# A change to a kernel

A Trainium2 kernel in raw Bass. Each change is traced through the code before it is run; then its result is given, and at the end why.

## The inputs

From the reference program:

~~~python
kernel_name = 'mk_xattn_ffn_d1_seqx_r8_817af8'
~~~

The reference program's inputs, by name, type and shape:

~~~text
x: float32 [8, 256, 128]
ctx_1024: float32 [8, 256, 128]
L0_xattn_Wi_w: float32 [8, 384]
L0_xattn_Wi_b: float32 [8]
L0_xattn_Wf_w: float32 [8, 384]
L0_xattn_Wf_b: float32 [8]
L0_xattn_gn_w: float32 [128]
L0_xattn_gn_b: float32 [128]
L0_ffn_router_w: float32 [128, 8]
L0_ffn_w1: float32 [8, 128, 128]
L0_ffn_w2: float32 [8, 128, 128]
L0_ffn_shared_gate_up: float32 [128, 256]
L0_ffn_shared_down: float32 [128, 128]
L0_ffn_shared_gate_w: float32 [128, 1]
~~~

## The kernel

This version passes the check below. Parts that the changes do not touch are left out, as marked.

~~~python
import numpy as np
from contextlib import ExitStack
import concourse.bass as bass
from concourse import mybir
B, S, D = 8, 256, 128
H, HD = 8, 16
E = 8
P = 128
C = 64
NT = B * S // P
TPB = S // P
NC = S // C
VW = HD + 1
HW = H * VW
BH = B * H
GRP = 4
NG = NT // GRP
HB = B // 2
HR = HB * H
EPS = 1e-5
NEG = -1e30
K_ID = 0
K_TRI = K_ID + P
K_IOTA = K_TRI + C
K_ONE = K_IOTA + E
K_HALF = K_ONE + 1
K_MASK = K_HALF + TPB * H
K_COLS = K_MASK + HW
def xattn_moe(nc, x_d, ctx_d, wi_d, wf_d, bi_d, bf_d, gnw_d, gnb_d, router_d, gate_d, w1_d, w2_d, gu_d,
              down_d, const_d, sel_d, m_scratch, out_d):
    f32, f16, u32 = mybir.dt.float32, mybir.dt.float16, mybir.dt.uint32
    ALU, ACT, AX = mybir.AluOpType, mybir.ActivationFunctionType, mybir.AxisListType
    ctx = ExitStack()
    with ctx:
        def sb(name, shape, dt=f32):
            return ctx.enter_context(nc.sbuf_tensor(name, shape, dt))
        def sem(name):
            return ctx.enter_context(nc.semaphore(name))
        const = sb("const", [P, K_COLS])
        sel = sb("sel", [64, E + 1, P], f16)
# ... lines 41 to 53 left out
        bi = sb("bi", [BH, 1])
# ... lines 55 to 71 left out
        csum = sb("csum", [BH, S])
        gg = sb("gg", [BH, S])
        mm = sb("mm", [BH, S])
# ... lines 75 to 79 left out
        tok = sb("tok", [P, 10, B, H])
        T_G, T_EM, T_WQ, T_WK = 0, 2, 4, 6
        qblk = sb("qblk", [P, 2, 2, H, S], f16)
        mb = sb("mb", [P, 2, TPB, H, C])
        dd = sb("dd", [P, 2, TPB, H, C])
        ct = sb("ct", [P, 2, TPB, H, C])
        ct2 = sb("ct2", [P, 2, 2, TPB, H, C], f16)
# ... lines 87 to 120 left out
        yT = sb("yT", [P, S])
        ob = sb("ob", [P, 2, TPB, D])
        ident = const[:, K_ID:K_ID + P]
        tri = const[:, K_TRI:K_TRI + C]
        iota = const[:, K_IOTA:K_IOTA + E]
        mask = const[:, K_MASK:K_MASK + HW]
        one = const[:, K_ONE:K_ONE + 1]
        neghalf = const[:, K_HALF:K_HALF + TPB * H]
        bank = [ctx.enter_context(nc.psum_tensor(f"bank{i}", [P, 512], f32)) for i in range(8)]
        pS = bank[0:2]
# ... lines 131 to 134 left out
        consts_in, gatew_in, gn_in, ffn_in = sem("consts_in"), sem("gatew_in"), sem("gn_in"), sem("ffn_in")
        x_in = [sem(f"x_in{g}") for g in range(NG)]
        ctx_in = [sem(f"ctx_in{g}") for g in range(NG)]
        m_out, m_in, q_in, out_done = sem("m_out"), [sem("m_in0"), sem("m_in1")], \
            [sem("q_in0"), sem("q_in1")], [sem("out_done0"), sem("out_done1")]
        zeros_set, ones_set = sem("zeros_set"), sem("ones_set")
        var1_ready, rstd1_ready, q_ready = sem("var1_ready"), sem("rstd1_ready"), sem("q_ready")
        qT_done, kT_done, qT_hi, kT_hi, qT_lo, kT_lo = (sem(n) for n in (
            "qT_done", "kT_done", "qT_hi", "kT_hi", "qT_lo", "kT_lo"))
        qT_copied = sem("qT_copied")
        v_hi, v_lo = sem("v_hi"), sem("v_lo")
# ... lines 146 to 148 left out
        m_ready, negR_ready, md_ready, fac_ready = sem("m_ready"), sem("negR_ready"), sem("md_ready"), \
            sem("fac_ready")
        tokT_done, tok_ready = sem("tokT_done"), sem("tok_ready")
        w1_in, w1_hi, w1_lo = sem("w1_in"), sem("w1_hi"), sem("w1_lo")
        dve_chain, pool_chain = sem("dve_chain"), sem("pool_chain")
        expo0_ready = sem("expo0_ready")
        kw_ready, expo_ready, decay_ready, xg_ready = sem("kw_ready"), sem("expo_ready"), \
            sem("decay_ready"), sem("xg_ready")
        scores_done, ct_ready, ct_hi, ct_lo = sem("scores_done"), sem("ct_ready"), sem("ct_hi"), sem("ct_lo")
        state_done, cst_ready, intra_done, inter_done, y_ready = sem("state_done"), sem("cst_ready"), \
            sem("intra_done"), sem("inter_done"), sem("y_ready")
# ... lines 160 to 176 left out
        HSESS = E // 2 + 1
        block = ctx.enter_context(nc.Block())
        def store(sp, b):
            if b < B - 1:
                sp.wait_ge(ob_ready, b + 1)
            else:
                sp.wait_ge(last_ready, 1)
            sp.dma_start(o_v[:, b * TPB:(b + 1) * TPB, :], ob[:, b % 2]).then_inc(out_done[b % 2], 16)
        def normalise(dve, g):
            dve.wait_ge(rstd1_ready, g + 1)
            for t in range(g * GRP, (g + 1) * GRP):
                ins = nc.vector.tensor_scalar(q[:, t], xs[:, t], mv1[:, t, 0:1], rs1[:, t:t + 1],
                                              ALU.subtract, ALU.mult)
            ins.then_inc(q_ready, 1)
        def m_copy(eng, hf):
            r = slice(hf * HR, (hf + 1) * HR)
            eng.wait_ge(m_ready, hf + 1)
            eng.dma_start(m_scratch[:, r, :].rearrange("n r i -> r n i"),
                          mm[r, :].rearrange("r (n i) -> r n i", n=NC)).then_inc(m_out, 16)
        def m_rows(eng, b):
            if b >= 2:
                eng.wait_ge(decay_ready, b - 1)
            for half in range(2):
                src = m_scratch[half::2, b * H:(b + 1) * H, :].rearrange("(o t) h i -> o t (h i)", o=1)\
                    .to_broadcast([C, TPB, H * C])
                eng.dma_start(mb[half * C:(half + 1) * C, b % 2].rearrange("p t h i -> p t (h i)"),
                              src).then_inc(m_in[b % 2], 16)
        def mask_tile(eng, b, t):
            return eng.tensor_tensor(
                dd[:, b % 2, t], tri.rearrange("p (o i) -> p o i", o=1).to_broadcast([P, H, C]),
                tok[:, T_G + t, b, :].rearrange("p (h o) -> p h o", o=1).to_broadcast([P, H, C]), ALU.add)
        def minus_m(eng, k, ts):
            ddf = dd[:, k, ts].rearrange("p t h i -> p (t h i)")
            return eng.tensor_tensor(ddf, ddf, mb[:, k, ts].rearrange("p t h i -> p (t h i)"), ALU.subtract)
        def ct_low(eng, k):
            return eng.tensor_tensor(
                ct2[:, k, 1].rearrange("p t h i -> p (t h i)"), ct[:, k].rearrange("p t h i -> p (t h i)"),
                ct2[:, k, 0].rearrange("p t h i -> p (t h i)"), ALU.subtract)
        QBANK = (bank[0], bank[1], bank[5], bank[5])
        CBANK = (bank[2], bank[3], bank[2], bank[6])
        @block.sync
        def _(sp):
            def tiles(g):
                a = g * GRP
                sp.dma_start(xs[:, a:a + GRP, :], x_v[:, a:a + GRP, :]).then_inc(x_in[g], 16)
                sp.dma_start(cx[:, a:a + GRP, :], c_v[:, a:a + GRP, :]).then_inc(ctx_in[g], 16)
            tiles(0)
            sp.dma_start(const[:, :], const_d).then_inc(consts_in, 16)
            tiles(1)
            sp.dma_start(wg[0:H, :], wi_d).then_inc(gatew_in, 16)
            sp.dma_start(wg[H:2 * H, :], wf_d).then_inc(gatew_in, 16)
            sp.dma_start(bi[:, :], bi_d).then_inc(gatew_in, 16)
            sp.dma_start(bf[:, :], bf_d).then_inc(gatew_in, 16)
            tiles(2)
            tiles(3)
            sp.dma_start(gnw[:, :], gnw_d).then_inc(gn_in, 16)
            sp.dma_start(gnb[:, :], gnb_d).then_inc(gn_in, 16)
            def q_planes(b):
                g = b * TPB // GRP
                sp.wait_ge(zeros_set, 2)
                sp.wait_ge(qT_hi, g + 1)
                sp.wait_ge(qT_lo, g + 1)
                if b >= 2:
                    sp.wait_ge(scores_done, TPB * (b - 1))
                for h in range(H):
                    r = slice(h * HD, (h + 1) * HD)
                    sp.dma_start(qblk[r, b % 2, :, h, :], qT2[r, :, b * S:(b + 1) * S])\
                        .then_inc(q_in[b % 2], 16)
            q_planes(0)
            q_planes(1)
            sp.dma_start(w1[:, 0:E, :], w1_d.rearrange("e d f -> d e f")).then_inc(w1_in, 16)
            sp.dma_start(w1[:, E:E + 2, :], gu_d.rearrange("d (g f) -> d g f", g=2)).then_inc(w1_in, 16)
            sp.dma_start(w2[:, 0:E, :], w2_d.rearrange("e f d -> f e d")).then_inc(ffn_in, 16)
            sp.dma_start(w2[:, E, :], down_d).then_inc(ffn_in, 16)
            sp.dma_start(wr[:, 0:E], router_d).then_inc(ffn_in, 16)
            sp.dma_start(wr[:, E:E + 1], gate_d).then_inc(ffn_in, 16)
            sp.dma_start(sel[:, :, :], sel_d).then_inc(ffn_in, 16)
            for b in range(B):
                if b == 1:
                    m_copy(sp, 1)
                if b + 2 < B:
                    if b + 2 == HB:
                        sp.wait_ge(m_out, 32)
                    m_rows(sp, b + 2)
                    q_planes(b + 2)
                if b >= 2:
                    store(sp, b - 2)
            for b in range(B - 2, B):
                store(sp, b)
            for k in range(2):
                sp.wait_ge(out_done[k], 16 * (B // 2))
        @block.gpsimd
        def _(pool):
            G = nc.gpsimd
# ... lines 271 to 276 left out
            G.memset(qblk[:, 1].rearrange("p a h s -> p (a h s)").bitcast(f32), 0.0).then_inc(zeros_set, 1)
            pool.wait_ge(consts_in, 16)
            def inverse_root(g):
                pool.wait_ge(var1_ready, g + 1)
                s = slice(g * GRP, (g + 1) * GRP)
                G.tensor_tensor(rs1[:, s], ve1[:, s], neghalf[:, 0:GRP], ALU.pow).then_inc(rstd1_ready, 1)
            def values_low(g):
                pool.wait_ge(v_hi, g + 1)
                a = slice(g * GRP, (g + 1) * GRP)
                G.tensor_tensor(v2[:, 1, a, :, 0:HD], vc[:, a].rearrange("p t (h d) -> p t h d", h=H),
                                v2[:, 0, a, :, 0:HD], ALU.subtract).then_inc(v_lo, 1)
            def masked_g(b):
                if b >= 2:
                    pool.wait_ge(ct_ready, TPB * (b - 1))
                if b == HB:
                    pool.wait_ge(tok_ready, 2)
                for t in range(TPB if b >= 1 else 1):
                    ins = mask_tile(G, b, t)
                ins.then_inc(pool_chain, 1)
            def exponent(b):
                k = b % 2
                pool.wait_ge(pool_chain, b + 1)
                pool.wait_ge(m_in[k], 32 * (b // 2 + 1))
                minus_m(G, k, slice(0, TPB if b >= 1 else 1)).then_inc(expo_ready, 1)
            def weighted_values(b):
                k = b % 2
                pool.wait_ge(vc_ready, b * TPB // GRP + 1)
                if b >= 2:
                    pool.wait_ge(state_done, b - 1)
                for v in range(4):
                    a = b * TPB + (1 if v == 3 else 0)
                    G.tensor_tensor(
                        kw[:, k, v, :, 0:HD], vc[:, a].rearrange("p (h d) -> p h d", h=H),
                        tok[:, T_WK + v, b, :].rearrange("p (h o) -> p h o", o=1).to_broadcast([P, H, HD]),
                        ALU.mult)
                G.tensor_copy(kw[:, k, :, :, HD], tok[:, T_WK:T_WK + 4, b, :]).then_inc(kw_ready, 1)
            def residual_bias(b):
                if b >= 2:
                    pool.wait_ge(x2_ready, b - 1)
                for t in range(TPB):
                    ins = G.tensor_tensor(xg[:, b % 2, t], xs[:, b * TPB + t], gnb[:, :], ALU.add)
                ins.then_inc(xg_ready, 1)
            def times_weight(b):
                pool.wait_ge(y_ready, b + 1)
                if b >= 1:
                    pool.wait_ge(x2_ready, b)
                G.tensor_tensor(yw[:, :, :].rearrange("p t (h d) -> p t h d", h=H), y[:, :, :, 0:HD],
                                gnw[:, :].rearrange("p (o h d) -> p o h d", o=1, h=H)
                                .to_broadcast([P, TPB, H, HD]), ALU.mult).then_inc(yw_ready, 1)
            def head_root(b):
                pool.wait_ge(ve_ready, b + 1)
                G.tensor_tensor(rstd[:, :], ve[:, :], neghalf, ALU.pow).then_inc(rstd_ready, 1)
            def token_root(b):
                pool.wait_ge(ve2_ready, b + 1)
                G.tensor_tensor(rs2[:, :], ve2[:, :], neghalf[:, 0:TPB], ALU.pow).then_inc(rs2_ready, 1)
            def finish(b):
                pool.wait_ge(back_copied, b + 1)
                G.tensor_tensor(ob[:, b % 2], ob[:, b % 2], x2[:, b % 2], ALU.add).then_inc(ob_ready, 1)
            inverse_root(0)
            inverse_root(1)
            inverse_root(2)
            pool.wait_ge(gn_in, 32)
            residual_bias(0)
            pool.wait_ge(tok_ready, 1)
            masked_g(0)
            weighted_values(0)
            exponent(0)
            inverse_root(3)
            masked_g(1)
            values_low(0)
            exponent(1)
            weighted_values(1)
            pool.wait_ge(w1_hi, 1)
            G.tensor_tensor(w12[:, 1], w1[:, :, :], w12[:, 0], ALU.subtract).then_inc(w1_lo, 1)
            times_weight(0)
            head_root(0)
            residual_bias(1)
            token_root(0)
            masked_g(2)
            exponent(2)
            values_low(1)
            weighted_values(2)
            for b in range(1, B):
                if 1 < b < B - 2:
                    masked_g(b + 2)
                    exponent(b + 2)
                times_weight(b)
                if b + 1 < B:
                    residual_bias(b + 1)
                head_root(b)
                if b == 1:
                    masked_g(b + 2)
                    exponent(b + 2)
                if b >= 2:
                    finish(b - 2)
                if b + 2 < B:
                    weighted_values(b + 2)
                token_root(b)
                if b % 2 == 0 and b // 2 + 1 < NG:
                    values_low(b // 2 + 1)
            finish(B - 2)
        @block.scalar
        def _(act):
            A = nc.scalar
            A.preload_act_table_set("natural_log_exp_and_others")
            def values_high(g):
                act.wait_ge(vc_ready, g + 1)
                a = slice(g * GRP, (g + 1) * GRP)
                A.copy(v2[:, 0, a, :, 0:HD], vc[:, a].rearrange("p t (h d) -> p t h d", h=H))\
                    .then_inc(v_hi, 1)
            def ctx_high(g):
                s = slice(g * GRP * P, (g + 1) * GRP * P)
                act.wait_ge(kT_done, g + 1)
                A.copy(kT2[:, 0, s], CBANK[g][:, :]).then_inc(kT_hi, 1)
            def q_high(g):
                s = slice(g * GRP * P, (g + 1) * GRP * P)
                act.wait_ge(qT_done, g + 1)
                A.copy(qT2[:, 0, s], QBANK[g][:, :]).then_inc(qT_hi, 1)
            def q_copy(g):
                s = slice(g * GRP * P, (g + 1) * GRP * P)
                act.wait_ge(qT_lo, g + 1)
                A.copy(qT[:, s], QBANK[g][:, :]).then_inc(qT_copied, 1)
            def softplus(hf):
                r = slice(hf * HR, (hf + 1) * HR)
                act.wait_ge(gatew_in, 64)
                act.wait_ge(gateT_done, hf + 1)
                A.activation(absf[r, :], bank[6][r, S:2 * S], ACT.Abs, bias=bf[r, :]).then_inc(abs_ready, 1)
                act.wait_ge(abs_ready, hf + 1)
                A.activation(ef[r, :], absf[r, :], ACT.Exp, scale=-1.0).then_inc(act_chain, 1)
                act.wait_ge(act_chain, hf + 1)
                A.activation(lf[r, :], ef[r, :], ACT.Ln, bias=one[r, :]).then_inc(ln_ready, 1)
            def factors(hf):
                r = slice(hf * HR, (hf + 1) * HR)
                act.wait_ge(negR_ready, hf + 1)
                for n in range(NC - 1):
                    A.activation(wk[r, n, 0:(n + 1) * C], gg[r, 0:(n + 1) * C], ACT.Exp,
                                 bias=negR[r, n:n + 1])
                    A.activation(wq[r, (n + 1) * C:(n + 2) * C], mm[r, (n + 1) * C:(n + 2) * C],
                                 ACT.Exp, bias=mm[r, (n + 1) * C - 1:(n + 1) * C], scale=-1.0)
                act.wait_ge(md_ready, hf + 1)
                A.activation(em[r, :], md[r, :], ACT.Exp, scale=-1.0).then_inc(fac_ready, 1)
            def decay(b):
                act.wait_ge(expo_ready, b + 1)
                if b == 0:
                    act.wait_ge(expo0_ready, 1)
                f = dd[:, b % 2].rearrange("p t h i -> p (t h i)")
                A.activation(f, f, ACT.Exp).then_inc(decay_ready, 1)
            def ct_high(b):
                k = b % 2
                act.wait_ge(ct_ready, TPB * (b + 1))
                if b >= 2:
                    act.wait_ge(intra_done, TPB * (b - 1))
                A.copy(ct2[:, k, 0].rearrange("p t h i -> p (t h i)"),
                       ct[:, k].rearrange("p t h i -> p (t h i)")).then_inc(ct_hi, 1)
            def xn_high(b):
                act.wait_ge(xnT_done, b + 1)
                A.copy(xnT2[:, 0], pX[:, 0:S]).then_inc(xnT_hi, 1)
            def router_exp(b):
                act.wait_ge(lm_ready, b + 1)
                A.activation(ex[:, :, :], lm[:, :, :], ACT.Exp).then_inc(ex_ready, 1)
            def silu(b, s):
                n = HSESS * b + s
                act.wait_ge(hid_done, n + 1)
                if n >= 2:
                    act.wait_ge(hc_ready, n - 1)
                w = 2 * S if s < HSESS - 1 else S
                A.activation(hh[:, n % 2].rearrange("p e s -> p (e s)")[:, 0:w], pH[n % 2][:, 0:w],
# ... lines 444 to 449 left out
            q_copy(1)
            ctx_high(2)
            softplus(0)
            m_copy(act, 0)
            factors(0)
            act.wait_ge(m_out, 16)
            m_rows(act, 0)
            m_rows(act, 1)
            q_high(2)
            ctx_high(3)
            decay(0)
            act.wait_ge(ones_set, 6)
            values_high(0)
            q_copy(2)
            ct_high(0)
            act.wait_ge(w1_in, 32)
            A.copy(w12[:, 0], w1[:, :, :]).then_inc(w1_hi, 1)
            decay(1)
            q_high(3)
            def cT_high(b):
                act.wait_ge(combT_done, b + 1)
                A.copy(cT2[0:E + 1, :], pX[0:E + 1, S:2 * S]).then_inc(cT_hi, 1)
            def experts_sum(b):
                act.wait_ge(down_done, HSESS * (b + 1))
                A.copy(yT[:, :], pY[:, 0:S]).then_inc(yT_ready, 1)
            def back_copy(b):
                act.wait_ge(back_done, b + 1)
                if b >= 2:
                    act.wait_ge(out_done[b % 2], 16 * (b // 2))
                A.copy(ob[:, b % 2].rearrange("p t d -> p (t d)"), pY[:, 0:S]).then_inc(back_copied, 1)
            def square(b):
                act.wait_ge(y_ready, b + 1)
                A.activation(sq[:, :, :], y[:, :, :, 0:HD].rearrange("p t h d -> p (t h) d"), ACT.Square)\
                    .then_inc(sq_ready, 1)
# ... lines 484 to 487 left out
            softplus(1)
            xn_high(0)
            factors(1)
            decay(2)
            for b in range(1, B + 1):
                f = b - 1
                if f >= 1:
# ... lines 495 to 512 left out
                    A.preload_act_table_set("natural_log_exp_and_others")
                    xn_high(b)
                if b + 2 < B:
                    decay(b + 2)
            experts_sum(B - 1)
        @block.tensor
        def _(pe):
            PAIR = ((0, 0), (1, 0), (0, 1))
            pe.wait_ge(consts_in, 16)
            def turn_ctx(g):
                pe.wait_ge(ctx_in[g], 16)
                for t in range(GRP):
                    ins = pe.transpose(CBANK[g][:, t * P:(t + 1) * P], cx[:, g * GRP + t], ident)
                ins.then_inc(kT_done, 1)
            def turn_q(g):
                pe.wait_ge(q_ready, g + 1)
                for t in range(GRP):
                    ins = pe.transpose(QBANK[g][:, t * P:(t + 1) * P], q[:, g * GRP + t, :], ident)
                ins.then_inc(qT_done, 1)
            def gates(g):
                pe.wait_ge(qT_lo, g + 1)
                pe.wait_ge(kT_lo, g + 1)
                for t in range(g * GRP, (g + 1) * GRP):
                    o = bank[4][:, t * 16:(t + 1) * 16]
                    s = slice(t * P, (t + 1) * P)
                    for j, src in enumerate((qT2, kT2)):
                        for i, (u, v) in enumerate(PAIR):
                            ins = pe.matmul(o, src[:, u, s], wg2[:, v, j],
                                            start=(i + j == 0), stop=(i == 2 and j == 1))
                return ins
            def keep_busy(o, n):
                for i in range(n):
                    pe.matmul(o[:, :], kT2[:, 0, 0:P], kT2[:, 0, 0:512], start=True, stop=True)
            def turn_gates(hf):
# ... lines 547 to 552 left out
                ins.then_inc(gateT_done, 1)
            def turn_factors(hf):
                r = slice(hf * HR, (hf + 1) * HR)
                pe.wait_ge(fac_ready, hf + 1)
                pe.wait_ge(md_ready, hf + 1)
                if hf:
                    pe.wait_ge(tok_ready, hf)
                parts = [gg[r, 0:P], gg[r, P:S], em[r, 0:P], em[r, P:S], wq[r, 0:P], wq[r, P:S],
                         wk[r, 0, 0:P], wk[r, 1, 0:P], wk[r, 2, 0:P], wk[r, 2, P:S]]
                for i, part in enumerate(parts):
                    ins = pe.transpose(bank[7][:, i * HR:(i + 1) * HR], part, ident[r, r])
                ins.then_inc(tokT_done, 1)
            def scores(b, t):
                k = b % 2
                pe.wait_ge(q_in[k], 16 * H * (b // 2 + 1))
                if b == 0:
                    pe.wait_ge(qT_copied, t + 1)
                if b >= 1:
                    pe.wait_ge(ct_ready, TPB * (b - 1) + t + 1)
                for i, (u, v) in enumerate(PAIR):
                    for half in range(2):
                        n = 2 * t + half
                        a = b * S + n * C
                        ins = pe.matmul(pS[t][half * C:(half + 1) * C, :], kT2[:, u, a:a + C],
                                        qblk[:, k, v, :, n * C:(n + 1) * C],
                                        start=(i == 0), stop=(i == 2))
                ins.then_inc(scores_done, 1)
# ... lines 580 to 588 left out
            def intra(b, t, hs):
                k = b % 2
                if t == 0 and hs[0] == 0:
                    pe.wait_ge(ct_lo, b + 1)
                    pe.wait_ge(v_lo, b * TPB // GRP + 1)
                    if b >= 1:
                        pe.wait_ge(y_ready, b)
                for h in hs:
                    for i, (u, v) in enumerate(PAIR):
                        for half in range(2):
                            r = slice(half * C, (half + 1) * C)
                            ins = pe.matmul(pP[r, t * HW + h * VW:t * HW + (h + 1) * VW],
                                            ct2[r, k, u, t, h, :], v2[r, v, b * TPB + t, h, :],
                                            start=(i == 0), stop=(i == 2))
                if hs[-1] == H - 1:
                    ins.then_inc(intra_done, 1)
            LOW, HIGH = range(H // 2), range(H // 2, H)
            def inter(b):
                k = b % 2
                pe.wait_ge(cst_ready, b + 1)
                for n in range(1, NC):
                    t, half = n // 2, n % 2
                    a = b * S + n * C
                    ins = pe.matmul(pC[half * C:(half + 1) * C, t * HW:(t + 1) * HW], qT[:, a:a + C],
                                    cst[:, k, n - 1].rearrange("p h v -> p (h v)"), start=True, stop=True)
                ins.then_inc(inter_done, 1)
# ... lines 615 to 620 left out
            def logits(b):
                pe.wait_ge(xnT_lo, b + 1)
                for t in range(TPB):
                    s = slice(t * P, (t + 1) * P)
                    for i, (u, v) in enumerate(PAIR):
                        ins = pe.matmul(pX[:, S + t * (E + 1):S + (t + 1) * (E + 1)], xnT2[:, u, s], wr2[:, v],
                                        start=(i == 0), stop=(i == 2))
                ins.then_inc(logits_done, 1)
# ... lines 629 to 654 left out
            def down(b, s):
                n = HSESS * b + s
                pe.wait_ge(hc_ready, n + 1)
                if s == 0 and b >= 1:
                    pe.wait_ge(back_copied, b)
                for j in range(2 if s < HSESS - 1 else 1):
                    e = 2 * s + j
                    ins = pe.matmul(pY[:, 0:S], w2[:, e], hc[:, n % 2, j], start=(e == 0), stop=(e == E))
                ins.then_inc(down_done, 1)
            def back(b):
                pe.wait_ge(yT_ready, b + 1)
                for t in range(TPB):
                    ins = pe.transpose(pY[:, t * P:(t + 1) * P], yT[:, t * P:(t + 1) * P], ident)
                ins.then_inc(back_done, 1)
# ... lines 669 to 680 left out
            gates(0)
            gates(1).then_inc(gates_done, 1)
            turn_gates(0)
            scores(0, 0)
            scores(0, 1)
            turn_factors(0)
            turn_q(2)
            turn_ctx(3)
            keep_busy(bank[2], 12)
            states(0)
            scores(1, 0)
            scores(1, 1)
            inter(0)
            intra(0, 0, range(H))
            intra(0, 1, range(H))
            pe.wait_ge(qT_copied, 3)
            turn_q(3)
            states(1)
# ... lines 699 to 704 left out
            xn_turn(0)
            intra(1, 1, range(H))
            logits(0)
            pe.wait_ge(w1_lo, 1)
            pe.wait_ge(qT_copied, NG)
            for b in range(1, B + 1):
                f = b - 1
# ... lines 712 to 726 left out
                if b == 1:
                    pe.wait_ge(tok_ready, 2)
                weights(f, 0)
                if ahead:
# ... lines 731 to 736 left out
                hidden(f, 4)
                if ahead:
                    inter(b + 1)
                if ahead:
                    keep_busy(pS[0], 1)
                weights(f, 3)
                down(f, 2)
                if ahead:
# ... lines 745 to 750 left out
                down(f, 3)
                if ahead:
                    intra(b + 1, 1, LOW)
                if ahead:
                    keep_busy(pS[0], 1)
                down(f, 4)
                if ahead:
                    intra(b + 1, 1, HIGH)
                if b < B:
                    logits(b)
            back(B - 1)
        @block.vector
        def _(dve):
            V = nc.vector
            chain = [0]
            def step(ins):
                chain[0] += 1
                ins.then_inc(dve_chain, 1)
                return chain[0]
            def settle(n=None):
                dve.wait_ge(dve_chain, chain[0] if n is None else n)
            def link(ins):
                step(ins)
                settle()
# ... lines 775 to 806 left out
            def gate_rows(hf):
# ... lines 808 to 811 left out
                link(V.tensor_scalar(mf[r, :], gf, bf[r, :], 0.0, ALU.add, ALU.min))
                dve.wait_ge(ln_ready, hf + 1)
                link(V.tensor_tensor_scan(csum[r, :], mf[r, :], lf[r, :], 0.0, ALU.add, ALU.subtract))
                link(V.scalar_tensor_tensor(gg[r, :], gi, bi[r, :], csum[r, :], ALU.add, ALU.subtract))
                V.tensor_tensor_scan(mm[r, :], gg[r, :], gg[r, :], -3e38, ALU.max, ALU.max)\
                    .then_inc(m_ready, 1)
                dve.wait_ge(m_ready, hf + 1)
                V.tensor_scalar(negR[r, :], mm[r, C - 1::C], -1.0, None, ALU.mult).then_inc(negR_ready, 1)
                V.tensor_tensor(md[r, :], csum[r, :], mm[r, :], ALU.add).then_inc(md_ready, 1)
            def token_factors(hf):
                dve.wait_ge(tokT_done, hf + 1)
                V.tensor_copy(tok[:, :, hf * HB:(hf + 1) * HB].rearrange("p i b h -> p i (b h)"),
                              bank[7][:, 0:10 * HR].rearrange("p (i r) -> p i r", i=10))\
                    .then_inc(tok_ready, 1)
                dve.wait_ge(tok_ready, hf + 1)
            def centre(g):
                dve.wait_ge(ctx_in[g], 16)
# ... lines 829 to 831 left out
                V.scalar_tensor_tensor(vc[:, a].rearrange("p t (h d) -> p (t h) d", h=H), over(vsum[:, hs], HD),
                                       -1.0 / HD, x, ALU.mult, ALU.add).then_inc(vc_ready, 1)
            V.memset(qblk[:, 0].rearrange("p a h s -> p (a h s)").bitcast(f32), 0.0).then_inc(zeros_set, 1)
            moments(0, stats(0))
# ... lines 836 to 844 left out
            link(V.tensor_copy(wg2[:, 0], wgs[:, :, :]))
            V.tensor_tensor(wg2[:, 1], wgs[:, :, :], wg2[:, 0], ALU.subtract).then_inc(wg_split, 1)
            ctx_low(1)
            q_low(1)
# ... lines 849 to 854 left out
            normalise(dve, 2)
            n = stats(3)
            token_factors(0)
            step(mask_tile(V, 0, 1))
            moments(3, n)
            settle()
            dve.wait_ge(m_in[0], 32)
            minus_m(V, 0, slice(1, 2)).then_inc(expo0_ready, 1)
            q_low(2)
            def scores_decay(b, t):
                k = b % 2
                dve.wait_ge(decay_ready, b + 1)
                dve.wait_ge(scores_done, TPB * b + t + 1)
                V.scalar_tensor_tensor(ct[:, k, t].rearrange("p h i -> p (h i)"), pS[t][:, :],
                                       HD ** -0.5, dd[:, k, t].rearrange("p h i -> p (h i)"),
                                       ALU.mult, ALU.mult).then_inc(ct_ready, 1)
            def states(b):
                dve.wait_ge(state_done, b + 1)
                if b >= 2:
                    dve.wait_ge(inter_done, b - 1)
                V.tensor_tensor(cst[:, b % 2].rearrange("p n h v -> p n (h v)"),
                                pC[:, 0:3 * HW].rearrange("p (n m) -> p n m", n=3),
                                mask.rearrange("p (o m) -> p o m", o=1).to_broadcast([P, 3, HW]),
                                ALU.mult).then_inc(cst_ready, 1)
            def sums(b):
                dve.wait_ge(inter_done, b + 1)
# ... lines 881 to 1056 left out
            dve.wait_ge(back_done, B)
            dve.wait_ge(out_done[k], 16 * ((B - 1) // 2))
            V.tensor_tensor(ob[:, k], pY[:, 0:S].rearrange("p (t d) -> p t d", t=TPB), x2[:, k], ALU.add)\
                .then_inc(last_ready, 1)
def constants():
    c = np.zeros((P, K_COLS), np.float32)
    p = np.arange(P)
    c[:, K_ID:K_ID + P] = np.eye(P)
    c[:, K_TRI:K_TRI + C] = np.where(np.arange(C)[None, :] < (p % C)[:, None], NEG, 0)
    c[:, K_IOTA:K_IOTA + E] = np.arange(E)
    c[:, K_ONE] = 1
    c[:, K_HALF:K_HALF + TPB * H] = -0.5
    for h in range(H):
        c[h * HD:(h + 1) * HD, K_MASK + h * VW:K_MASK + (h + 1) * VW] = HD ** -0.5
    sel = np.zeros((64, E + 1, P), np.float16)
    for e in range(E + 1):
        sel[e, e] = 1
        sel[32 + e, e] = 1
    return c, sel
def kernel(**inputs):
    import numpy as _np
    import concourse.bacc as _bacc
    from concourse import mybir as _mybir
    from concourse.bass_utils import run_bass_kernel_spmd as _run
    nc = _bacc.Bacc("TRN2", target_bir_lowering=False, num_devices=1)
    a = {k: _np.ascontiguousarray(v) for k, v in inputs.items()}
    const, sel = constants()
    named = [("x", a["x"]), ("ctx", a["ctx_1024"]), ("wi", a["L0_xattn_Wi_w"]), ("wf", a["L0_xattn_Wf_w"]),
             ("bi", _np.tile(a["L0_xattn_Wi_b"], B).reshape(BH, 1)),
             ("bf", _np.tile(a["L0_xattn_Wf_b"], B).reshape(BH, 1)),
             ("gnw", _np.tile(a["L0_xattn_gn_w"], (P, 1))), ("gnb", _np.tile(a["L0_xattn_gn_b"], (P, 1))),
             ("router", a["L0_ffn_router_w"]), ("gate", a["L0_ffn_shared_gate_w"]), ("w1", a["L0_ffn_w1"]),
             ("w2", a["L0_ffn_w2"]), ("gu", a["L0_ffn_shared_gate_up"]), ("down", a["L0_ffn_shared_down"]),
             ("const", const), ("sel", sel)]
    arrays, args = {}, []
    for name, v in named:
        arrays[f"in_{name}"] = v
        args.append(nc.dram_tensor(f"in_{name}", v.shape, _mybir.dt.from_np(v.dtype),
                                   kind="ExternalInput").ap())
    args.append(nc.dram_tensor("m_scratch", (NC, BH, C), _mybir.dt.float32, kind="Internal").ap())
    args.append(nc.dram_tensor("out_0", (B, S, D), _mybir.dt.float32, kind="ExternalOutput").ap())
    xattn_moe(nc, *args)
    r = _run(nc, [arrays], core_ids=[0])
    return r.results[0]["out_0"]
~~~

## The check

Each version is built for the chip and then run in the instruction-level simulator with its race detector on. The run must end, and the outputs must be finite and agree with the reference within bounds. A version can fail by a data race, a semaphore race, a deadlock, NaN or inf, wrong values, a read of memory that it has not written, or a refusal by the build. The simulator fills memory that was never written with NaN and refuses most reads of bytes that still belong to an earlier tile.

## Change 1, to the kernel above

~~~diff
--- before.py
+++ after.py
@@ -19,16 +19,20 @@
 HR = HB * H
 EPS = 1e-5
 NEG = -1e30
+NP = 3
+KG = H * NP
+KM = KG + NP
+KE = KM + C
 K_ID = 0
-K_TRI = K_ID + P
-K_IOTA = K_TRI + C
+K_IOTA = K_ID + P
 K_ONE = K_IOTA + E
 K_HALF = K_ONE + 1
 K_MASK = K_HALF + TPB * H
 K_COLS = K_MASK + HW
 def xattn_moe(nc, x_d, ctx_d, wi_d, wf_d, bi_d, bf_d, gnw_d, gnb_d, router_d, gate_d, w1_d, w2_d, gu_d,
-              down_d, const_d, sel_d, m_scratch, out_d):
+              down_d, const_d, sel_d, gl_d, mr_d, out_d):
     f32, f16, u32 = mybir.dt.float32, mybir.dt.float16, mybir.dt.uint32
+    bf16, u16 = mybir.dt.bfloat16, mybir.dt.uint16
     ALU, ACT, AX = mybir.AluOpType, mybir.ActivationFunctionType, mybir.AxisListType
     ctx = ExitStack()
     with ctx:
@@ -80,7 +84,12 @@
         tok = sb("tok", [P, 10, B, H])
         T_G, T_EM, T_WQ, T_WK = 0, 2, 4, 6
         qblk = sb("qblk", [P, 2, 2, H, S], f16)
-        mb = sb("mb", [P, 2, TPB, H, C])
+        pg = sb("pg", [BH, NP, S], bf16)
+        pm = sb("pm", [BH, NP, S], bf16)
+        gres = sb("gres", [BH, S])
+        mres = sb("mres", [BH, S])
+        gl = sb("gl", [P, B * S], bf16)
+        mr = sb("mr", [P, 2, H, S], bf16)
         dd = sb("dd", [P, 2, TPB, H, C])
         ct = sb("ct", [P, 2, TPB, H, C])
         ct2 = sb("ct2", [P, 2, 2, TPB, H, C], f16)
@@ -121,7 +130,6 @@
         yT = sb("yT", [P, S])
         ob = sb("ob", [P, 2, TPB, D])
         ident = const[:, K_ID:K_ID + P]
-        tri = const[:, K_TRI:K_TRI + C]
         iota = const[:, K_IOTA:K_IOTA + E]
         mask = const[:, K_MASK:K_MASK + HW]
         one = const[:, K_ONE:K_ONE + 1]
@@ -135,8 +143,11 @@
         consts_in, gatew_in, gn_in, ffn_in = sem("consts_in"), sem("gatew_in"), sem("gn_in"), sem("ffn_in")
         x_in = [sem(f"x_in{g}") for g in range(NG)]
         ctx_in = [sem(f"ctx_in{g}") for g in range(NG)]
-        m_out, m_in, q_in, out_done = sem("m_out"), [sem("m_in0"), sem("m_in1")], \
+        m_in, q_in, out_done = [sem("m_in0"), sem("m_in1")], \
             [sem("q_in0"), sem("q_in1")], [sem("out_done0"), sem("out_done1")]
+        outer_in, g_in = sem("outer_in"), [sem("g_in0"), sem("g_in1")]
+        gplanes_ready, mplanes_ready = sem("gplanes_ready"), sem("mplanes_ready")
+        pairs_done, gg_ready, split_chain = sem("pairs_done"), sem("gg_ready"), sem("split_chain")
         zeros_set, ones_set = sem("zeros_set"), sem("ones_set")
         var1_ready, rstd1_ready, q_ready = sem("var1_ready"), sem("rstd1_ready"), sem("q_ready")
         qT_done, kT_done, qT_hi, kT_hi, qT_lo, kT_lo = (sem(n) for n in (
@@ -151,9 +162,7 @@
         tokT_done, tok_ready = sem("tokT_done"), sem("tok_ready")
         w1_in, w1_hi, w1_lo = sem("w1_in"), sem("w1_hi"), sem("w1_lo")
         dve_chain, pool_chain = sem("dve_chain"), sem("pool_chain")
-        expo0_ready = sem("expo0_ready")
-        kw_ready, expo_ready, decay_ready, xg_ready = sem("kw_ready"), sem("expo_ready"), \
-            sem("decay_ready"), sem("xg_ready")
+        kw_ready, decay_ready, xg_ready = sem("kw_ready"), sem("decay_ready"), sem("xg_ready")
         scores_done, ct_ready, ct_hi, ct_lo = sem("scores_done"), sem("ct_ready"), sem("ct_hi"), sem("ct_lo")
         state_done, cst_ready, intra_done, inter_done, y_ready = sem("state_done"), sem("cst_ready"), \
             sem("intra_done"), sem("inter_done"), sem("y_ready")
@@ -188,26 +197,19 @@
                 ins = nc.vector.tensor_scalar(q[:, t], xs[:, t], mv1[:, t, 0:1], rs1[:, t:t + 1],
                                               ALU.subtract, ALU.mult)
             ins.then_inc(q_ready, 1)
-        def m_copy(eng, hf):
-            r = slice(hf * HR, (hf + 1) * HR)
-            eng.wait_ge(m_ready, hf + 1)
-            eng.dma_start(m_scratch[:, r, :].rearrange("n r i -> r n i"),
-                          mm[r, :].rearrange("r (n i) -> r n i", n=NC)).then_inc(m_out, 16)
+        def g_rows(eng, hf):
+            eng.wait_ge(outer_in, 48)
+            eng.wait_ge(gplanes_ready, hf + 1)
+            for b in range(hf * HB, (hf + 1) * HB):
+                eng.dma_start(gl[0:KG, b * S:(b + 1) * S],
+                              pg[b * H:(b + 1) * H].rearrange("h p s -> h (p s)")).then_inc(g_in[hf], 16)
         def m_rows(eng, b):
+            eng.wait_ge(outer_in, 48)
+            eng.wait_ge(mplanes_ready, b // HB + 1)
             if b >= 2:
-                eng.wait_ge(decay_ready, b - 1)
-            for half in range(2):
-                src = m_scratch[half::2, b * H:(b + 1) * H, :].rearrange("(o t) h i -> o t (h i)", o=1)\
-                    .to_broadcast([C, TPB, H * C])
-                eng.dma_start(mb[half * C:(half + 1) * C, b % 2].rearrange("p t h i -> p t (h i)"),
-                              src).then_inc(m_in[b % 2], 16)
-        def mask_tile(eng, b, t):
-            return eng.tensor_tensor(
-                dd[:, b % 2, t], tri.rearrange("p (o i) -> p o i", o=1).to_broadcast([P, H, C]),
-                tok[:, T_G + t, b, :].rearrange("p (h o) -> p h o", o=1).to_broadcast([P, H, C]), ALU.add)
-        def minus_m(eng, k, ts):
-            ddf = dd[:, k, ts].rearrange("p t h i -> p (t h i)")
-            return eng.tensor_tensor(ddf, ddf, mb[:, k, ts].rearrange("p t h i -> p (t h i)"), ALU.subtract)
+                eng.wait_ge(pairs_done, TPB * (b - 1))
+            for p in range(NP):
+                eng.dma_start(mr[KG + p:KG + p + 1, b % 2], pm[b * H:(b + 1) * H, p]).then_inc(m_in[b % 2], 16)
         def ct_low(eng, k):
             return eng.tensor_tensor(
                 ct2[:, k, 1].rearrange("p t h i -> p (t h i)"), ct[:, k].rearrange("p t h i -> p (t h i)"),
@@ -242,8 +244,14 @@
                     r = slice(h * HD, (h + 1) * HD)
                     sp.dma_start(qblk[r, b % 2, :, h, :], qT2[r, :, b * S:(b + 1) * S])\
                         .then_inc(q_in[b % 2], 16)
+            sp.dma_start(gl[KG:KE, :].bitcast(u16), gl_d).then_inc(outer_in, 16)
+            for k in range(2):
+                sp.dma_start(mr[0:KE, k].rearrange("k h s -> k (h s)").bitcast(u16), mr_d).then_inc(outer_in, 16)
             q_planes(0)
             q_planes(1)
+            g_rows(sp, 0)
+            m_rows(sp, 0)
+            m_rows(sp, 1)
             sp.dma_start(w1[:, 0:E, :], w1_d.rearrange("e d f -> d e f")).then_inc(w1_in, 16)
             sp.dma_start(w1[:, E:E + 2, :], gu_d.rearrange("d (g f) -> d g f", g=2)).then_inc(w1_in, 16)
             sp.dma_start(w2[:, 0:E, :], w2_d.rearrange("e f d -> f e d")).then_inc(ffn_in, 16)
@@ -253,10 +261,8 @@
             sp.dma_start(sel[:, :, :], sel_d).then_inc(ffn_in, 16)
             for b in range(B):
                 if b == 1:
-                    m_copy(sp, 1)
+                    g_rows(sp, 1)
                 if b + 2 < B:
-                    if b + 2 == HB:
-                        sp.wait_ge(m_out, 32)
                     m_rows(sp, b + 2)
                     q_planes(b + 2)
                 if b >= 2:
@@ -285,19 +291,6 @@
                 a = slice(g * GRP, (g + 1) * GRP)
                 G.tensor_tensor(v2[:, 1, a, :, 0:HD], vc[:, a].rearrange("p t (h d) -> p t h d", h=H),
                                 v2[:, 0, a, :, 0:HD], ALU.subtract).then_inc(v_lo, 1)
-            def masked_g(b):
-                if b >= 2:
-                    pool.wait_ge(ct_ready, TPB * (b - 1))
-                if b == HB:
-                    pool.wait_ge(tok_ready, 2)
-                for t in range(TPB if b >= 1 else 1):
-                    ins = mask_tile(G, b, t)
-                ins.then_inc(pool_chain, 1)
-            def exponent(b):
-                k = b % 2
-                pool.wait_ge(pool_chain, b + 1)
-                pool.wait_ge(m_in[k], 32 * (b // 2 + 1))
-                minus_m(G, k, slice(0, TPB if b >= 1 else 1)).then_inc(expo_ready, 1)
             def weighted_values(b):
                 k = b % 2
                 pool.wait_ge(vc_ready, b * TPB // GRP + 1)
@@ -332,19 +325,26 @@
             def finish(b):
                 pool.wait_ge(back_copied, b + 1)
                 G.tensor_tensor(ob[:, b % 2], ob[:, b % 2], x2[:, b % 2], ALU.add).then_inc(ob_ready, 1)
+            def g_planes(hf):
+                r = slice(hf * HR, (hf + 1) * HR)
+                pool.wait_ge(gg_ready, hf + 1)
+                G.tensor_copy(pg[r, 0], gg[r, :]).then_inc(split_chain, 1)
+                pool.wait_ge(split_chain, 3 * hf + 1)
+                G.tensor_tensor(gres[r, :], gg[r, :], pg[r, 0], ALU.subtract).then_inc(split_chain, 1)
+                pool.wait_ge(split_chain, 3 * hf + 2)
+                G.tensor_copy(pg[r, 1], gres[r, :]).then_inc(split_chain, 1)
+                pool.wait_ge(split_chain, 3 * hf + 3)
+                G.tensor_tensor(pg[r, 2], gres[r, :], pg[r, 1], ALU.subtract).then_inc(gplanes_ready, 1)
             inverse_root(0)
             inverse_root(1)
             inverse_root(2)
+            g_planes(0)
             pool.wait_ge(gn_in, 32)
             residual_bias(0)
             pool.wait_ge(tok_ready, 1)
-            masked_g(0)
             weighted_values(0)
-            exponent(0)
             inverse_root(3)
-            masked_g(1)
             values_low(0)
-            exponent(1)
             weighted_values(1)
             pool.wait_ge(w1_hi, 1)
             G.tensor_tensor(w12[:, 1], w1[:, :, :], w12[:, 0], ALU.subtract).then_inc(w1_lo, 1)
@@ -352,24 +352,20 @@
             head_root(0)
             residual_bias(1)
             token_root(0)
-            masked_g(2)
-            exponent(2)
+            g_planes(1)
+            pool.wait_ge(gplanes_ready, 2)
             values_low(1)
             weighted_values(2)
             for b in range(1, B):
-                if 1 < b < B - 2:
-                    masked_g(b + 2)
-                    exponent(b + 2)
                 times_weight(b)
                 if b + 1 < B:
                     residual_bias(b + 1)
                 head_root(b)
-                if b == 1:
-                    masked_g(b + 2)
-                    exponent(b + 2)
                 if b >= 2:
                     finish(b - 2)
                 if b + 2 < B:
+                    if b + 2 == HB:
+                        pool.wait_ge(tok_ready, 2)
                     weighted_values(b + 2)
                 token_root(b)
                 if b % 2 == 0 and b // 2 + 1 < NG:
@@ -415,12 +411,10 @@
                                  ACT.Exp, bias=mm[r, (n + 1) * C - 1:(n + 1) * C], scale=-1.0)
                 act.wait_ge(md_ready, hf + 1)
                 A.activation(em[r, :], md[r, :], ACT.Exp, scale=-1.0).then_inc(fac_ready, 1)
-            def decay(b):
-                act.wait_ge(expo_ready, b + 1)
-                if b == 0:
-                    act.wait_ge(expo0_ready, 1)
-                f = dd[:, b % 2].rearrange("p t h i -> p (t h i)")
-                A.activation(f, f, ACT.Exp).then_inc(decay_ready, 1)
+            def decay(b, t):
+                act.wait_ge(pairs_done, TPB * b + t + 1)
+                A.activation(dd[:, b % 2, t].rearrange("p h i -> p (h i)"), pS[0][:, :], ACT.Exp)\
+                    .then_inc(decay_ready, 1)
             def ct_high(b):
                 k = b % 2
                 act.wait_ge(ct_ready, TPB * (b + 1))
@@ -450,21 +444,19 @@
             q_copy(1)
             ctx_high(2)
             softplus(0)
-            m_copy(act, 0)
             factors(0)
-            act.wait_ge(m_out, 16)
-            m_rows(act, 0)
-            m_rows(act, 1)
             q_high(2)
             ctx_high(3)
-            decay(0)
+            decay(0, 0)
+            decay(0, 1)
             act.wait_ge(ones_set, 6)
             values_high(0)
             q_copy(2)
             ct_high(0)
             act.wait_ge(w1_in, 32)
             A.copy(w12[:, 0], w1[:, :, :]).then_inc(w1_hi, 1)
-            decay(1)
+            decay(1, 0)
+            decay(1, 1)
             q_high(3)
             def cT_high(b):
                 act.wait_ge(combT_done, b + 1)
@@ -488,7 +480,8 @@
             softplus(1)
             xn_high(0)
             factors(1)
-            decay(2)
+            decay(2, 0)
+            decay(2, 1)
             for b in range(1, B + 1):
                 f = b - 1
                 if f >= 1:
@@ -513,7 +506,8 @@
                     A.preload_act_table_set("natural_log_exp_and_others")
                     xn_high(b)
                 if b + 2 < B:
-                    decay(b + 2)
+                    decay(b + 2, 0)
+                    decay(b + 2, 1)
             experts_sum(B - 1)
         @block.tensor
         def _(pe):
@@ -562,8 +556,24 @@
                 for i, part in enumerate(parts):
                     ins = pe.transpose(bank[7][:, i * HR:(i + 1) * HR], part, ident[r, r])
                 ins.then_inc(tokT_done, 1)
+            def pairs(b, t):
+                k = b % 2
+                pe.wait_ge(g_in[b // HB], 16 * HB)
+                pe.wait_ge(m_in[k], 16 * NP * (b // 2 + 1))
+                if t == 1:
+                    pe.wait_ge(decay_ready, TPB * b + 1)
+                if b >= 1:
+                    pe.wait_ge(ct_ready, TPB * b)
+                for half in range(2):
+                    n = 2 * t + half
+                    a = b * S + n * C
+                    ins = pe.matmul(pS[0][half * C:(half + 1) * C, :], gl[0:KE, a:a + C],
+                                    mr[0:KE, k, :, n * C:(n + 1) * C], start=True, stop=True)
+                ins.then_inc(pairs_done, 1)
             def scores(b, t):
                 k = b % 2
+                if t == 0:
+                    pe.wait_ge(decay_ready, TPB * (b + 1))
                 pe.wait_ge(q_in[k], 16 * H * (b // 2 + 1))
                 if b == 0:
                     pe.wait_ge(qT_copied, t + 1)
@@ -681,13 +691,18 @@
             gates(0)
             gates(1).then_inc(gates_done, 1)
             turn_gates(0)
+            turn_factors(0)
+            pe.wait_ge(qT_copied, 2)
+            turn_q(2)
+            turn_ctx(3)
+            pairs(0, 0)
+            pairs(0, 1)
             scores(0, 0)
             scores(0, 1)
-            turn_factors(0)
-            turn_q(2)
-            turn_ctx(3)
             keep_busy(bank[2], 12)
             states(0)
+            pairs(1, 0)
+            pairs(1, 1)
             scores(1, 0)
             scores(1, 1)
             inter(0)
@@ -705,6 +720,8 @@
             xn_turn(0)
             intra(1, 1, range(H))
             logits(0)
+            pairs(2, 0)
+            pairs(2, 1)
             pe.wait_ge(w1_lo, 1)
             pe.wait_ge(qT_copied, NG)
             for b in range(1, B + 1):
@@ -737,8 +754,8 @@
                 hidden(f, 4)
                 if ahead:
                     inter(b + 1)
-                if ahead:
-                    keep_busy(pS[0], 1)
+                if b + 2 < B:
+                    pairs(b + 2, 0)
                 weights(f, 3)
                 down(f, 2)
                 if ahead:
@@ -751,13 +768,13 @@
                 down(f, 3)
                 if ahead:
                     intra(b + 1, 1, LOW)
-                if ahead:
-                    keep_busy(pS[0], 1)
                 down(f, 4)
                 if ahead:
                     intra(b + 1, 1, HIGH)
                 if b < B:
                     logits(b)
+                if b + 2 < B:
+                    pairs(b + 2, 1)
             back(B - 1)
         @block.vector
         def _(dve):
@@ -812,11 +829,17 @@
                 link(V.tensor_scalar(mf[r, :], gf, bf[r, :], 0.0, ALU.add, ALU.min))
                 dve.wait_ge(ln_ready, hf + 1)
                 link(V.tensor_tensor_scan(csum[r, :], mf[r, :], lf[r, :], 0.0, ALU.add, ALU.subtract))
-                link(V.scalar_tensor_tensor(gg[r, :], gi, bi[r, :], csum[r, :], ALU.add, ALU.subtract))
+                V.scalar_tensor_tensor(gg[r, :], gi, bi[r, :], csum[r, :], ALU.add, ALU.subtract)\
+                    .then_inc(gg_ready, 1)
+                dve.wait_ge(gg_ready, hf + 1)
                 V.tensor_tensor_scan(mm[r, :], gg[r, :], gg[r, :], -3e38, ALU.max, ALU.max)\
                     .then_inc(m_ready, 1)
                 dve.wait_ge(m_ready, hf + 1)
                 V.tensor_scalar(negR[r, :], mm[r, C - 1::C], -1.0, None, ALU.mult).then_inc(negR_ready, 1)
+                link(V.tensor_scalar(pm[r, 0], mm[r, :], -1.0, None, ALU.mult))
+                link(V.scalar_tensor_tensor(mres[r, :], mm[r, :], -1.0, pm[r, 0], ALU.mult, ALU.subtract))
+                link(V.tensor_copy(pm[r, 1], mres[r, :]))
+                V.tensor_tensor(pm[r, 2], mres[r, :], pm[r, 1], ALU.subtract).then_inc(mplanes_ready, 1)
                 V.tensor_tensor(md[r, :], csum[r, :], mm[r, :], ALU.add).then_inc(md_ready, 1)
             def token_factors(hf):
                 dve.wait_ge(tokT_done, hf + 1)
@@ -855,15 +878,11 @@
             normalise(dve, 2)
             n = stats(3)
             token_factors(0)
-            step(mask_tile(V, 0, 1))
             moments(3, n)
-            settle()
-            dve.wait_ge(m_in[0], 32)
-            minus_m(V, 0, slice(1, 2)).then_inc(expo0_ready, 1)
             q_low(2)
             def scores_decay(b, t):
                 k = b % 2
-                dve.wait_ge(decay_ready, b + 1)
+                dve.wait_ge(decay_ready, TPB * b + t + 1)
                 dve.wait_ge(scores_done, TPB * b + t + 1)
                 V.scalar_tensor_tensor(ct[:, k, t].rearrange("p h i -> p (h i)"), pS[t][:, :],
                                        HD ** -0.5, dd[:, k, t].rearrange("p h i -> p (h i)"),
@@ -1062,7 +1081,6 @@
     c = np.zeros((P, K_COLS), np.float32)
     p = np.arange(P)
     c[:, K_ID:K_ID + P] = np.eye(P)
-    c[:, K_TRI:K_TRI + C] = np.where(np.arange(C)[None, :] < (p % C)[:, None], NEG, 0)
     c[:, K_IOTA:K_IOTA + E] = np.arange(E)
     c[:, K_ONE] = 1
     c[:, K_HALF:K_HALF + TPB * H] = -0.5
@@ -1072,7 +1090,16 @@
     for e in range(E + 1):
         sel[e, e] = 1
         sel[32 + e, e] = 1
-    return c, sel
+    one = 0x3F80
+    gl = np.zeros((KE - KG, B * S), np.uint16)
+    gl[0:NP] = one
+    gl[NP:] = one * (np.arange(B * S)[None, :] % C == np.arange(C)[:, None])
+    mr = np.zeros((KE, H, S), np.uint16)
+    for h in range(H):
+        mr[h * NP:(h + 1) * NP, h] = one
+    neg = np.float32(NEG).view(np.uint32) >> 16
+    mr[KM:] = (neg * (np.arange(S)[None, :] % C < np.arange(C)[:, None]))[:, None, :]
+    return c, sel, gl, mr.reshape(KE, H * S)
 def kernel(**inputs):
     import numpy as _np
     import concourse.bacc as _bacc
@@ -1080,20 +1107,19 @@
     from concourse.bass_utils import run_bass_kernel_spmd as _run
     nc = _bacc.Bacc("TRN2", target_bir_lowering=False, num_devices=1)
     a = {k: _np.ascontiguousarray(v) for k, v in inputs.items()}
-    const, sel = constants()
+    const, sel, gl, mr = constants()
     named = [("x", a["x"]), ("ctx", a["ctx_1024"]), ("wi", a["L0_xattn_Wi_w"]), ("wf", a["L0_xattn_Wf_w"]),
              ("bi", _np.tile(a["L0_xattn_Wi_b"], B).reshape(BH, 1)),
              ("bf", _np.tile(a["L0_xattn_Wf_b"], B).reshape(BH, 1)),
              ("gnw", _np.tile(a["L0_xattn_gn_w"], (P, 1))), ("gnb", _np.tile(a["L0_xattn_gn_b"], (P, 1))),
              ("router", a["L0_ffn_router_w"]), ("gate", a["L0_ffn_shared_gate_w"]), ("w1", a["L0_ffn_w1"]),
              ("w2", a["L0_ffn_w2"]), ("gu", a["L0_ffn_shared_gate_up"]), ("down", a["L0_ffn_shared_down"]),
-             ("const", const), ("sel", sel)]
+             ("const", const), ("sel", sel), ("gl", gl), ("mr", mr)]
     arrays, args = {}, []
     for name, v in named:
         arrays[f"in_{name}"] = v
         args.append(nc.dram_tensor(f"in_{name}", v.shape, _mybir.dt.from_np(v.dtype),
                                    kind="ExternalInput").ap())
-    args.append(nc.dram_tensor("m_scratch", (NC, BH, C), _mybir.dt.float32, kind="Internal").ap())
     args.append(nc.dram_tensor("out_0", (B, S, D), _mybir.dt.float32, kind="ExternalOutput").ap())
     xattn_moe(nc, *args)
     r = _run(nc, [arrays], core_ids=[0])
~~~

### Trace

1. Hunks, in order.
- Constants: NP=3, KG=24, KM=27, KE=91; K_TRI is gone; arguments gl_d and mr_d replace m_scratch.
- SBUF: `mb` is out; pg, pm, gres, mres, gl and mr are in.
- Semaphores: m_out, expo0_ready and expo_ready are out; outer_in, g_in[2], gplanes_ready, mplanes_ready, pairs_done, gg_ready and split_chain are in.
- Helpers: m_copy, mask_tile and minus_m are out; g_rows is new and m_rows is rewritten.
- sync: three constant loads, g_rows and m_rows.
- gpsimd: masked_g and exponent are out, g_planes is in, and the tok_ready 2 wait moves.
- scalar: decay(b, t) reads `pS[0]` and writes dd.
- tensor: pairs writes bank 0; the prologue is reordered; two keep_busy(pS[0]) are replaced.
- vector: gg_ready, the pm planes, and the mask step removed; scores_decay has new counts.
- Host: gl and mr tables.

2. Does the matmul compute the old exponent? gl row 3h+p holds plane p of g, and mr has one there only in head h's columns. gl rows 24..26 are one against the planes of -m. gl row 27+j' is one where key%64 = j', and mr has NEG where i%64 < j'. The result is g_j - m_i, plus NEG where i < j, which is what `tri` gave. Three bf16 planes carry fp32's bits. NEG's upper 16 bits are a finite bf16 near -1e30, so the exp gives 0. The uint32 and int64 products are assigned into uint16 arrays and fit. Columns n*C go to rows half*C with n=2t+half, as in scores. The values agree.

3. Is the matmul legal? Both operands are bf16 from partition 0, with K=91. Each half writes 64 partitions × 512 fp32, one bank, in different quadrants, with start=True. It has the same output and moving shape as `scores`.

4. Are all 91 rows written? gl[24:91] comes from gl_d [67,2048]. gl[0:24] comes per batch from pg. mr[0:91] is loaded for both k. Rows 24..26 are overwritten by m_rows only after `wait_ge(outer_in, 48)`, and three DMAs × 16 = 48. `pairs` waits g_in = 64 (four DMAs) and m_in = 48*(b//2+1) (three per batch), so full counts only.

5. Does the flattening land properly? The source is [8,768] in order h,(p,s) and the destination is [24,256]; flat order gives row 3h+p. In m_rows, [8,256] goes to [1,8,256], 2048 elements each. The shapes of the two sides differ. The Trainium skill's DMA engine page treats the two patterns' slowest dims separately, so hardware likely permits it. Whether the builder insists on equal shapes is not printed; this remains a small risk.

6. Plane production. Pool: split_chain takes three increments per half, with waits 3hf+1, +2, +3 before each dependent op; for hf=1 these are 4, 5, 6. Plane 2 increments gplanes_ready. DVE: pm[0], mres and pm[1] are each linked, then pm[2] increments mplanes_ready. mm is read after the m_ready wait. gg's reader on Pool waits gg_ready, and DVE's own scan waits it as well. Start partitions are 0 and 32. No GpSimd operand is in PSUM.

7. Bank 0 by hand. pairs(0,0) writes after `pe.wait_ge(qT_copied, 2)`, so QBANK[0] has been read. decay(0,0) waits pairs_done 1. pairs(0,1) waits decay_ready 1. decay(0,1) waits 2. scores(0,0) waits decay_ready 2. scores(0,1) goes to bank 1. pairs(1,0) waits ct_ready 2, so DVE has read bank 0. Middle, b=4: pairs(4,0) waits ct_ready 8, pairs(4,1) waits decay_ready 9, scores(4,0) waits 10. Last, b=7: 14, 15, 16. Every change of owner has a wait.

8. Removed waits. masked_g's ct_ready guarded the reuse of dd. Now decay(b,t) waits pairs_done 2b+t+1, and pairs(b) had waited ct_ready 2b, which covers batch b-2's reads of dd. mr reuse: m_rows(b) waits pairs_done 2(b-1), so both pairs of b-2 are complete. tok_ready 2 is kept before weighted_values(4). The DVE `settle()` belonged to the removed mask step.

9. Does the reordered prologue deadlock? PE: turn_factors(0) needs fac_ready 1 from ACT factors(0), which precedes q_high(2). turn_q(2) needs q_ready 3; DVE normalise(2) needs inverse_root(2), which Pool issues before g_planes(0). DVE then takes token_factors(0), and tokT_done comes from turn_factors(0), already issued. pairs(0,0) needs SP's g_rows(0), behind q_planes(1), which only needs group 0. ACT's q_high(2) and ctx_high(3) need turn_q(2) and turn_ctx(3), both placed before pairs. No cycle.

10. Batch 1: scores(1,0) needs decay_ready 4. ACT before that needs ct_ready 2, qT_lo 3 and w1_in; SP loads w1 after m_rows(1), which has no pairs wait. None of these needs PE work after scores(1,0). q_high(3) sits after decay(1,1), so turn_q(3) being later is harmless.

11. Batch 2: pairs(2,1) needs decay(2,0), which follows softplus(1), xn_high(0) and factors(1). gate_rows(1)'s place on DVE is not printed, but factors(1) precedes ACT's loop, so it cannot depend on ACT's loop results. g_planes(1) follows token_root(0); SP's g_rows(1) then m_rows(3) feed pairs(3,0) in loop b=1. SP's m_rows(2) waits pairs_done 2 only.

12. Loop: pairs(b+2,0) waits ct_ready 2(b+2), needing scores_decay(b+1,1) before DVE work that depends on weights(f,3). DVE's loop is left out. The old keep_busy(pS[0],1) in this place already relied on bank 0 being read by then, following inter's cst_ready wait, which suggests that order. pairs(b+2,1) waits decay(b+2,0), at the end of ACT's loop b; it needs xn_high(b), whose turn precedes logits(b). SP's m_rows(5) sits behind store(0), which needs back(0), earlier than pairs(5,0). This closes as far as it is printed. Whether a left-out keep_busy still targets pS[0] cannot be seen.

13. turn_ctx(3) overwrites bank 6, where the gates are read; it still follows turn_factors(0), which waits md_ready 1 and fac_ready 1. keep_busy(bank[2]) has more waits in front than before.

14. Space: mb frees 8192 B and the const tile 256 B; 1536+1536+1024+1024+4096+8192 = 17408 B are added, net 8960 B per partition. The full total cannot be formed; the printed tiles are far from 208 KiB.

15. Weighing: no fault was found. The riskiest access is bank 0 shared by pairs, decay and scores, closed by `pe.wait_ge(decay_ready, TPB * (b + 1))` and `pe.wait_ge(ct_ready, TPB * b)`. Leftover risk lies in the DMA shape forms and the unseen loop order. The version is expected to pass.

Verdict before the run: it passes the check (chance of passing: 77 in 100).

### Result

The version passed the check. It also gave the right result on a Trainium2 chip.

## Why change 1 passed

A near version failed with a data race:

~~~text
RaceCondition: Serialization hazard (Pool instruction with Q7 core 0 reading SBUF partitions 32-47 then Pool instruction with Q7 core 2 reading SBUF partitions 32-47): the earlier instruction is Pool instruction #43 and engine Pool is only synchronized with Pool instructions through #42 when the current instruction issues; two Q7 cores both reading, or both writing, the same 16 SBUF partitions at the same time can corrupt data and hang the Pool engine (seen on trn2 hardware). Make the Pool engine wait for the earlier instruction's completion before it issues the current one.
Earlier instruction:
[cut]
~~~

From that version to this one:

~~~diff
--- before.py
+++ after.py
@@ -354,4 +354,5 @@
             token_root(0)
             g_planes(1)
+            pool.wait_ge(gplanes_ready, 2)
             values_low(1)
             weighted_values(2)
~~~

The weakest place is the Pool queue after `g_planes(1)`. Its instructions work on `r` = partitions 32 to 63. Q7 cores count from the operand's start, so core 0 handles partitions 32-47 there. The next compute, `values_low(1)`, starts at partition 0, so core 2 handles 32-47. Pool issue order does not hold one core back for another. The Trainium skill's GPSIMD Engine Reference says consecutive Pool instructions are no barrier between cores, and the message adds that two cores both reading the same 16 partitions can corrupt data and hang the engine.

The last split writes `pg[r, 2]` and increments `gplanes_ready`. `pool.wait_ge(gplanes_ready, 2)` makes Pool wait for that completion. The near version lacks only this line. Its message names core 0, then core 2, on partitions 32-47, with Pool synchronized through #42 and not #43. The `split_chain` waits cover the earlier instructions of `g_planes(1)`, and only the added wait covers its last one, so #43 is that last `tensor_tensor`; the next Pool compute is in `values_low(1)`, whose `v_hi` wait does not cover it. Inside `g_planes` each `split_chain` wait covers the previous instruction. `g_planes(0)` starts at partition 0, as its neighbours do, and needs no such wait. The entry from `token_root(0)` into `g_planes(1)` rests on `gg_ready` 2, whose DVE order is left out; the passing run shows no hazard there.

The trace in hindsight. Step 6 noted "Start partitions are 0 and 32" but never asked which Q7 core serves partitions 32-47, and no step closed on `pool.wait_ge(gplanes_ready, 2)`. The outcome was reached without the real risk; steps 2 to 8 closed the arithmetic, planes and bank 0 soundly.
Step 11 is false: "m_rows(2) waits pairs_done 2 only". It also waits `outer_in` 48 and `mplanes_ready` 1. The same step has `g_rows(1)` feed `pairs(3,0)`, but that call waits `g_in[0]`, which `g_rows(0)` fills; `g_rows(1)` only stands ahead of `m_rows(3)` in SP's queue, and first feeds `pairs(4,0)`.
Steps 11 and 12 rested partly on left-out DVE and PE loops, and step 12 inferred order from an old `keep_busy`. The result settles step 5's doubt about DMA shapes, step 12's loop order and step 14's space.

To carry over. When a change adds Pool instructions on a partition range starting above 0, work out the Q7 core for each 16 partitions in them and in their Pool neighbours, and find a completion wait wherever the cores differ.
